# Building the first output block's FFN weights moved from the first attention tile to the end of the attention phase, with new homes for its codes, one-hots and PSUM banks

A Trainium2 kernel in raw Bass, reviewed for correctness before it was run.

## The reference

~~~python
import numpy as np
import jax
import jax.numpy as jnp
def _softmax(x, axis=-1):
    return jax.nn.softmax(x, axis=axis)
def _gelu(x):
    return jax.nn.gelu(x, approximate=True)
def _silu(x):
    return jax.nn.silu(x)
def _sigmoid(x):
    return jax.nn.sigmoid(x)
def _layernorm(x, axis=-1, eps=1e-05):
    m = jnp.mean(x, axis=axis, keepdims=True)
    v = jnp.var(x, axis=axis, keepdims=True)
    return (x - m) / jnp.sqrt(v + eps)
def _scatter_add(tgt, idx, src, axis=0):
    return tgt.at[idx].add(src)
def _segment_sum(src, seg, n):
    return jax.ops.segment_sum(src, seg, n)
kernel_name = 'mk_xattn_ffn_d1_seqx_r2_bb4165'
def setup_inputs(seed: int=0):
    np.random.seed(seed)
    _w = jnp.asarray
    def _rec_inputs():
        import jax
        import jax.numpy as jnp
        _rk = jax.random.key(seed)
        x = -0.000125 + 0.9999 * jax.random.normal(jax.random.fold_in(_rk, 1), (2, 1024, 2048), jnp.float32)
        _lenS = 1024 - jax.random.randint(jax.random.fold_in(_rk, 7), (2,), 0, max(1, 1024 // 4) + 1, jnp.int32)
        _lenS2 = 2048 - jax.random.randint(jax.random.fold_in(_rk, 8), (2,), 0, max(1, 2048 // 4) + 1, jnp.int32)
        _ctx_4096P = jax.random.normal(jax.random.fold_in(_rk, 11), (2, 16, 2048), jnp.float32)
        _ctx_4096c = jax.random.dirichlet(jax.random.fold_in(_rk, 511), 0.3 * jnp.ones((16,), jnp.float32), (2, 2048))
        _ctx_4096t = jnp.einsum('bsk,bkd->bsd', _ctx_4096c, _ctx_4096P)
        _ctx_4096t = _ctx_4096t * jax.lax.rsqrt(jnp.mean(jnp.square(_ctx_4096t)) + 1e-12) * 0.953939
        ctx_4096 = -5.72187e-05 + 0.999849 * (_ctx_4096t + 0.3 * jax.random.normal(jax.random.fold_in(_rk, 611), (2, 2048, 2048), jnp.float32))
        return (x, ctx_4096)
    x, ctx_4096 = _rec_inputs()
    def _L0_xattn_setup():
        import jax, jax.numpy as jnp
        import numpy as np
        QMIN = 0.0
        QMAX = 255.0
        def fake_quant(x, scale, zp):
            s = scale.reshape(())
            z = zp.reshape(())
            q = jnp.clip(jnp.round(x / s + z), QMIN, QMAX)
            return (q - z) * s
        key = jax.random.key(seed)
        k1, k2 = jax.random.split(key)
        B, M, K, N = (4, 1024, 2048, 2048)
        x1 = jax.random.normal(k1, (B, M, K), dtype=jnp.float32)
        x2 = jax.random.normal(k2, (B, K, N), dtype=jnp.float32)
        x1_scale = jnp.full((1,), 8.0 / 255.0, dtype=jnp.float32)
        x1_zp = jnp.full((1,), 128.0, dtype=jnp.float32)
        x2_scale = jnp.full((1,), 8.0 / 255.0, dtype=jnp.float32)
        x2_zp = jnp.full((1,), 128.0, dtype=jnp.float32)
        return {'x1': x1, 'x2': x2, 'x1_scale': x1_scale, 'x1_zp': x1_zp, 'x2_scale': x2_scale, 'x2_zp': x2_zp}
    _L0_xattn_all = _L0_xattn_setup()
    _L0_xattn_in = {k: v for k, v in _L0_xattn_all.items() if k in ('x1_scale', 'x1_zp', 'x2_scale', 'x2_zp')}
    del _L0_xattn_all
    def _L0_ffn_setup():
        import jax, jax.numpy as jnp
        import numpy as np
        IN_F = 2048
        OUT_F = 2048
        C = 32
        NCL = 32
        SUB = IN_F // C
        CLS = OUT_F // NCL
        SIGMA = 10.0
        THRESH = 0.5
        def _expand(codes, codebooks):
            w = codebooks[jnp.arange(codes.shape[0])[:, None], codes]
            return jnp.transpose(w, (1, 0, 2)).reshape(codes.shape[1], -1)
        key = jax.random.key(seed)
        ks = jax.random.split(key, 6)
        x = jax.random.normal(ks[0], (4, 1024, IN_F), dtype=jnp.float32)
        codebooks = jax.random.normal(ks[1], (C, 128, SUB), dtype=jnp.float32) * 0.025
        centroids = jax.random.randint(ks[2], (NCL, C), 0, 128, dtype=jnp.int32)
        codes = jnp.repeat(centroids, CLS, axis=0)
        n_pert = max(1, round(0.25 * C))
        psel = jax.random.randint(ks[3], (OUT_F, n_pert), 0, C, dtype=jnp.int32)
        prep = jax.random.randint(ks[4], (OUT_F, n_pert), 0, 128, dtype=jnp.int32)
        rows = jnp.arange(OUT_F)[:, None]
        codes = codes.at[rows, psel].set(prep)
        bound = 1.0 / np.sqrt(IN_F)
        bias = jax.random.uniform(ks[5], (OUT_F,), dtype=jnp.float32, minval=-bound, maxval=bound)
        ln_weight = jnp.ones((NCL,), dtype=jnp.float32) * SIGMA
        return {'x': x, 'codebooks': codebooks, 'bias': bias, 'ln_weight': ln_weight, 'codes': codes.T.astype(jnp.int32), 'centroids': centroids.T.astype(jnp.int32)}
    _L0_ffn_all = _L0_ffn_setup()
    _L0_ffn_in = {k: v for k, v in _L0_ffn_all.items() if k in ('codebooks', 'bias', 'ln_weight', 'codes', 'centroids')}
    del _L0_ffn_all
    return {'x': x, 'ctx_4096': ctx_4096, 'L0_xattn_x1_scale': _L0_xattn_in['x1_scale'], 'L0_xattn_x1_zp': _L0_xattn_in['x1_zp'], 'L0_xattn_x2_scale': _L0_xattn_in['x2_scale'], 'L0_xattn_x2_zp': _L0_xattn_in['x2_zp'], 'L0_ffn_codebooks': _L0_ffn_in['codebooks'], 'L0_ffn_bias': _L0_ffn_in['bias'], 'L0_ffn_ln_weight': _L0_ffn_in['ln_weight'], 'L0_ffn_codes': _L0_ffn_in['codes'], 'L0_ffn_centroids': _L0_ffn_in['centroids']}
def reference(x, ctx_4096, L0_xattn_x1_scale, L0_xattn_x1_zp, L0_xattn_x2_scale, L0_xattn_x2_zp, L0_ffn_codebooks, L0_ffn_bias, L0_ffn_ln_weight, L0_ffn_codes, L0_ffn_centroids):
    import jax
    import jax.numpy as jnp
    def _L0_xattn_ref(x1, x2, x1_scale, x1_zp, x2_scale, x2_zp):
        import jax, jax.numpy as jnp
        import numpy as np
        QMIN = 0.0
        QMAX = 255.0
        def fake_quant(x, scale, zp):
            s = scale.reshape(())
            z = zp.reshape(())
            q = jnp.clip(jnp.round(x / s + z), QMIN, QMAX)
            return (q - z) * s
        q1 = fake_quant(x1, x1_scale, x1_zp)
        q2 = fake_quant(x2, x2_scale, x2_zp)
        return jnp.matmul(q1, q2)
    def _L0_ffn_ref(x, codebooks, bias, ln_weight, codes, centroids):
        import jax, jax.numpy as jnp
        import numpy as np
        IN_F = 2048
        OUT_F = 2048
        C = 32
        NCL = 32
        SUB = IN_F // C
        CLS = OUT_F // NCL
        SIGMA = 10.0
        THRESH = 0.5
        def _expand(codes, codebooks):
            w = codebooks[jnp.arange(codes.shape[0])[:, None], codes]
            return jnp.transpose(w, (1, 0, 2)).reshape(codes.shape[1], -1)
        shape = x.shape
        x2 = x.reshape(-1, shape[-1])
        cw = _expand(centroids, codebooks)
        dots = x2 @ cw.T
        mu = jnp.mean(dots, axis=-1, keepdims=True)
        var = jnp.var(dots, axis=-1, keepdims=True)
        dots = (dots - mu) * jax.lax.rsqrt(var + 1e-05) * ln_weight
        soft = jax.nn.softmax(dots, axis=-1)
        m = soft > THRESH
        qmask = jnp.any(m, axis=-1)
        cmask = jnp.any(m, axis=0)
        kmask = jnp.repeat(cmask, CLS)
        W = _expand(codes, codebooks)
        y = x2 @ W.T + bias
        y = y * (qmask[:, None] & kmask[None, :]).astype(y.dtype)
        return y.reshape(*shape[:-1], OUT_F)
    x = x + _L0_xattn_ref(_layernorm(x, axis=-1), ctx_4096, L0_xattn_x1_scale, L0_xattn_x1_zp, L0_xattn_x2_scale, L0_xattn_x2_zp)
    x = x + _L0_ffn_ref(_layernorm(x, axis=-1), L0_ffn_codebooks, L0_ffn_bias, L0_ffn_ln_weight, L0_ffn_codes, L0_ffn_centroids)
    return x
_drawn_inputs = setup_inputs
def setup_inputs(seed=0):
    import zlib
    import numpy as np
    out = dict(_drawn_inputs(seed))
    spreads = {'L0_ffn_ln_weight': (10.0, 0.6)}
    factors = {'L0_ffn_bias': 180.522}
    for name, (base, spread) in spreads.items():
        noise = np.random.default_rng([zlib.crc32(name.encode()), seed]).standard_normal(out[name].shape)
        drawn = base * np.exp(spread * noise) if base else spread * noise
        out[name] = jnp.asarray(drawn.astype(out[name].dtype))
    for name, factor in factors.items():
        out[name] = (out[name] * factor).astype(out[name].dtype)
    return out
~~~

## The kernel before

This version passed the check below.

Parts that the change does not touch are left out, as marked.

~~~python
from contextlib import ExitStack
import numpy as np
import concourse.bass as bass
from concourse import mybir
ALU = mybir.AluOpType
ACT = mybir.ActivationFunctionType
AX = mybir.AxisListType
F32 = mybir.dt.float32
F16 = mybir.dt.float16
U8 = mybir.dt.uint8
I32 = mybir.dt.int32
P = 128
NB = 512
EPS = 1e-5
X_SCALE = 256.0
W_TOP = 2.0 ** 14
TINY = 2.0 ** -100
def wait(engine, semaphore, value):
    if not (isinstance(value, int) and value <= 0):
        engine.wait_ge(semaphore, value)
class Tile:
    def __init__(self, t, half=None, odd=None):
# ... lines 23 to 25 left out
def xattn_ffn(nc, x, ctx, s1, z1, s2, z2, codebooks, bias, lnw, codes, centroids, out):
    B, S, D = x.shape
    K, N = ctx.shape[1], ctx.shape[2]
    C, J, SUB = codebooks.shape
    O = codes.shape[1]
    NCL = centroids.shape[1]
    T = B * S // P
    TB = T // B
    KP = K // (2 * P)
    KT = D // P
    OB = O // NB
    G = KT // 4
# ... lines 38 to 41 left out
    x1_dram = nc.dram_tensor("x1_spill", [T, P, D], F32).ap()
    xT_dram = nc.dram_tensor("x2T_spill", [T + 1, P, D], F32).ap()
    codes_dram = nc.dram_tensor("codes_u8", [OB, C, NB], U8).ap()
    cent_dram = nc.dram_tensor("centroids_u8", [C, NCL], U8).ap()
    with ExitStack() as es:
        def sb(name, shape, dt):
            return es.enter_context(nc.sbuf_tensor(name, shape, dt))
        def sem(name):
            return es.enter_context(nc.semaphore(name))
# ... lines 51 to 57 left out
        w0 = sb("w0", [P, KT, 2, NB], F16)
        q1 = sb("q1", [P, K], U8)
        cbh = sb("cbh", [P, C, SUB], F16)
        cbl = sb("cbl", [P, C, SUB], F16)
        id16 = sb("id16", [P, P], F16)
        id32 = sb("id32", [P, P], F32)
        cw = sb("cw", [P, KT, 2 * NCL], F16)
        scores = sb("scores", [P, T, NCL], F32)
        score_lo = sb("score_lo", [P, NCL], F32)
        tmask = sb("tmask", [P, T], F32)
        cmask = sb("cmask", [P, NCL], F32)
        lnw_b = sb("lnw_b", [P, NCL], F32)
        stats1 = sb("stats1", [P, 4, 6], F32)
        stats2 = sb("stats2", [P, 4, 6], F32)
        sv = sb("sv", [P, 32], F32)
        q2 = r_big[:, 0:KP * 2 * N].rearrange("p (k e n) -> p k e n", k=KP, e=2)
        c8 = r_big[:, KP * 2 * N:].bitcast(U8).rearrange("p (k e n) -> p k e n", k=KP, e=2)
        codes0 = r_big[:, 6 * 2 * N:8 * 2 * N].bitcast(U8)[:, 0:C * NB]
        xt = [r_x[:, 0:D], r_x[:, D:2 * D]]
        x1 = r_x1[:, :]
        x2 = r_x2[:, :]
        xT = r_xT[:, :].rearrange("p (v k t) -> p v k t", v=2, k=KT)
        stage = [region.rearrange("p (e n) -> p e n", e=2)
                 for region in (r_ctx[:, 0:N], r_ctx[:, N:2 * N], r_xT[:, :].bitcast(F32), r_x1[:, :])]
        q1T = [r_q1T[:, h * K:(h + 1) * K] for h in range(2)]
        cb32 = r_x1[:, :].rearrange("p (c s) -> p c s", c=C)
        codes32 = r_xT[0:C, :].bitcast(I32)
        cent32 = r_ctx[0:C, 0:NCL].bitcast(I32)
        codes8 = r_q1T[0:C, K:K + O // 2].bitcast(U8)
        cent8 = stats2[0:C, :, :].rearrange("p a b -> p (a b)").bitcast(U8)[:, 0:NCL]
        cent8_b = scores[:, :, :].rearrange("p a b -> p (a b)").bitcast(U8)[:, 0:C * NCL]
        cent_hot = r_q1T[:, K + O // 2:K + O // 2 + C * NCL]
        hot0 = [r_x2[:, h * NB:(h + 1) * NB].bitcast(F16) for h in range(2)]
        w123 = r_big[:, :].rearrange("p (w n) -> p w n", n=2 * NB)
        xo = [r_x[:, h * 3 * NB:(h + 1) * 3 * NB] for h in range(2)]
        y_u = r_x[:, 6 * NB:7 * NB]
        y_v = r_x[:, 7 * NB:8 * NB]
        bias_b = r_x1[:, :]
        xTin = [r_ctx[:, h * D:(h + 1) * D].bitcast(F16).rearrange("p (v k t) -> p v k t", v=2, k=KT)
                for h in range(2)]
        hot = [r_q1T[:, h * 2 * NB:(h + 1) * 2 * NB] for h in range(2)]
        code_g = [region.bitcast(U8) for region in (r_q1T[:, K:2 * K], r_xT[:, 0:D])]
        sm = [r_x2[:, h * T * NCL:(h + 1) * T * NCL].rearrange("p (t k) -> p t k", t=T) for h in range(3)]
        sm_col = [r_x2[:, 3 * T * NCL + h * T:3 * T * NCL + (h + 1) * T] for h in range(4)]
        def col(i, n=1):
            return sv[:, i:i + n]
        s1_c, s2_c, z1_c, z2_c = col(0), col(1), col(2), col(3)
        rs, ss, nz1, nz2 = col(4, 2), col(6), col(7), col(8)
        rs_pm, xs_pm = col(9, 2), col(11, 2)
        eps_c, mhalf, lane = col(13), col(14), col(15)
        wmax, wscale, winv = col(16), col(17), col(18)
        mv1, mv2 = col(19, 2), col(21, 2)
# ... lines 110 to 113 left out
        credits = sb("credits", [P, 4], F32)
        wpow = sb("wpow", [P, 2], F32)
        half_c = sb("half_c", [P, T], F32)
        ps = es.enter_context(nc.psum_tensor("ps", [P, 8, NB], F32))
        q_ps = ps[:, 4, :].bitcast(F16).rearrange("p (k t) -> p k t", k=KP)
        x_ps = [ps[:, 5, :], ps[:, 6, :]]
        s_ps = ps[:, 7, :]
        cw_ps = ps[:, 0:2, :].rearrange("p a b -> p (a b)").rearrange("p (k n) -> p k n", k=KT)
        w_ps = [ps[:, 4:6, :], ps[:, 6:8, :]]
        consts_loaded = sem("consts_loaded")
        cb_loaded = sem("cb_loaded")
        codes_loaded = sem("codes_loaded")
        cent_loaded = sem("cent_loaded")
        codes8_ready = sem("codes8_ready")
        cent8_ready = sem("cent8_ready")
        codes_stored = sem("codes_stored")
        cent_stored = sem("cent_stored")
        codes0_loaded = sem("codes0_loaded")
        cent_b_loaded = sem("cent_b_loaded")
        pool_consts = sem("pool_consts")
# ... lines 134 to 138 left out
        w_all = sem("w_absmax_all")
        w_scaled = sem("w_scale_steps")
        cbh_ready = sem("cbh_ready")
        cbl_ready = sem("cbl_ready")
        cent_hot_ready = sem("cent_hot_ready")
        cw_done = sem("cw_done")
        cw_ready = sem("cw_ready")
        hot0_ready = sem("hot0_ready")
        w0_built = sem("w0_built")
        w0_dve = sem("w0_drained_dve")
        w0_act = sem("w0_drained_act")
        x_loaded = [[sem(f"x_{half}_loaded_{parity}") for half in ("left", "right")] for parity in ("even", "odd")]
        ctx_loaded = [sem(f"ctx_stage{i}_loaded") for i in range(4)]
        c8_ready = sem("c8_ready")
        q2_act = sem("q2_by_act")
        q2_dve = sem("q2_by_dve")
        q2_used = sem("q2_used")
        st1_done = sem("stats1_done")
        mv1_ready = sem("mv1_ready")
        ln1_var, ln1_rstd, ln1_scale, ln1_prod, ln1_ready = [
# ... lines 159 to 188 left out
        xT_loaded = [sem("xT_loaded_even"), sem("xT_loaded_odd")]
        xo_loaded = [sem("xo_loaded_even"), sem("xo_loaded_odd")]
        y_done = sem("y_done")
        y_biased = sem("y_biased")
        y_early = sem("y_biased_first_tiles")
        y_masked = sem("y_masked")
        out_ready = sem("out_ready")
        out_stored = [sem("out_stored_even"), sem("out_stored_odd")]
        block = es.enter_context(nc.Block())
        CHUNKS = [[0, 1, 2], [3, 4, 5], [6, 7, 8], [9, 10, 11], [12, 13], [14, 15], [], []]
        def stage_of(b, k, h):
            if b == 0:
                return k % 2 * 2 + h, k // 2 + 1
            return h, k + (KP // 2 + 1)
        def q2_by_dve(b, k, h):
            return h == 0 if b else k == KP - 1
        HALVES = [(b, k, h) for b in range(B) for k in range(KP) for h in range(2)]
        def q2_wait(engine, b, k, h):
            dve = q2_by_dve(b, k, h)
            upto = HALVES[:HALVES.index((b, k, h)) + 1]
            engine.wait_ge(q2_dve if dve else q2_act, sum(q2_by_dve(*i) == dve for i in upto))
        def q2_free(engine, k):
            if k < KP - 2:
                engine.wait_ge(q2_used, k + 1)
            else:
                engine.wait_ge(main_done, 4 * TB)
        def walk(engine, tile, first, last):
            pairs = (last - first + 1) // 2
            with engine.Fori(0, pairs) as i:
# ... lines 218 to 220 left out
        def _(sp):
# ... lines 222 to 224 left out
            def load_ctx(b, k, h):
                if b == 0:
                    wait(sp, c8_ready, (k - 2) * 2 + h + 1 if k >= 2 else 0)
                else:
                    first = isinstance(k, int) and k == 0
                    sp.wait_ge(c8_ready, (KP - 2) * 2 + h + 1 if first else (KP + k - 1) * 2 + h + 1)
                i = stage_of(b, k, h)[0]
                sp.dma_start(stage[i], ctx_v[b][k, h]).then_inc(ctx_loaded[i], 16)
            load_x(Tile(0), 0)
            load_x(Tile(0), 1)
            for c, src in ((s1_c, s1), (s2_c, s2), (z1_c, z1), (z2_c, z2), (lnw_b[:, :], lnw)):
                sp.dma_start(c, src.partition_broadcast(P)).then_inc(consts_loaded, 16)
            sp.dma_start(codes32, codes).then_inc(codes_loaded, 16)
            sp.dma_start(cent32, centroids).then_inc(cent_loaded, 16)
            sp.dma_start(cb32, codebooks.rearrange("c j s -> j c s")).then_inc(cb_loaded, 16)
            sp.wait_ge(codes8_ready, 1)
            sp.dma_start(codes_dram.rearrange("b c n -> c b n"),
                         codes8.rearrange("c (b n) -> c b n", b=OB)).then_inc(codes_stored, 16)
            sp.wait_ge(cent8_ready, 1)
            sp.dma_start(cent_dram, cent8).then_inc(cent_stored, 16)
            load_ctx(0, 0, 0)
            load_ctx(0, 0, 1)
            sp.wait_ge(cent_stored, 16)
            sp.dma_start(cent8_b, cent_dram.rearrange("c k -> (c k)").partition_broadcast(P)).then_inc(cent_b_loaded, 16)
            sp.wait_ge(codes_stored, 16)
            sp.dma_start(codes0, codes_dram[0].rearrange("c n -> (c n)").partition_broadcast(P)).then_inc(codes0_loaded, 16)
            for k in range(1, KP):
                load_ctx(0, k, 0)
                if k == 1:
                    sp.wait_ge(cbl_ready, 1)
                load_ctx(0, k, 1)
                if k == 2:
                    load_x(Tile(1), 0)
                    load_x(Tile(1), 1)
            def halves(t, more_x, at_once):
                for h in range(2):
                    sp.wait_ge(x1_written, t.t * 4 + (2 * h + 2))
                    if more_x:
                        load_x(Tile(t.t + 2, t.half + 1, t.odd), h)
                    store_x1(t, h)
                    if h == int(at_once) and not (isinstance(t.t, int) and t.t == 0):
                        store_xT(t, -1)
            def tile(t, more_ctx=False, more_x=True, at_once=False):
# ... lines 268 to 271 left out
            def store_x1(t, h):
                cols = slice(h * D // 2, (h + 1) * D // 2)
                sp.dma_start(x1_dram[t.t][:, cols], x1[:, cols]).then_inc(x1_stored, 16)
            def load_xT(t):
                sp.dma_start(r_ctx[:, t.odd * D:(t.odd + 1) * D], xT_dram[t.t + 1]).then_inc(xT_loaded[t.odd], 16)
            def load_codes(g):
                odd = g.odd
                wait(sp, hot_ready, (g.t - 1) * 4)
                sp.dma_start(code_g[odd], codes_dram.rearrange("b (g c) n -> (b g) (c n)", c=8)[g.t + 4]
                             .partition_broadcast(P)).then_inc(group_loaded[odd], 16)
            def store_xT(t, d):
                sp.wait_ge(lo_ready, (t.t + d) * 4 + 4)
                sp.dma_start(xT_dram[t.t + (d + 1)], r_xT[:, :].bitcast(F32)).then_inc(xT_stored, 16)
            tile(Tile(0), more_ctx=True, at_once=True)
            walk(sp, lambda t: tile(t, more_ctx=True), 1, 6)
            tile(Tile(7), more_ctx=True, at_once=True)
            tile(Tile(8), at_once=True)
            walk(sp, lambda t: tile(t), 9, 12)
            tile(Tile(13))
            sp.wait_ge(c8_ready, 2 * KP * B)
            sp.wait_ge(xT_stored, 16 * 13)
            load_xT(Tile(0))
            load_xT(Tile(1))
            tile(Tile(14), more_x=False)
            tile(Tile(15), more_x=False)
            sp.wait_ge(main_done, 4 * T)
            load_codes(Tile(0))
            sp.wait_ge(y_done, 1)
            load_xT(Tile(2))
            store_xT(Tile(15), 0)
            sp.wait_ge(xT_stored, 16 * T)
            sp.wait_ge(score_done, T)
            load_codes(Tile(1))
            sp.wait_ge(x1_stored, 32 * T)
            sp.wait_ge(x2_ready, T)
            sp.dma_start(bias_b, bias.partition_broadcast(P)).then_inc(bias_loaded, 16)
            def load_x1(t, stored, blocks):
                wait(sp, out_stored[t.odd], stored)
                sp.dma_start(xo[t.odd][:, 0:len(blocks) * NB],
                             x1_dram[t.t][:, blocks[0] * NB:(blocks[-1] + 1) * NB]).then_inc(xo_loaded[t.odd], 16)
            def step2(t, products, stored, blocks, group=None):
                if group is not None:
                    load_codes(group)
                sp.wait_ge(y_done, products)
                load_xT(t)
                load_x1(t, stored, blocks)
            def store(t, n_out, blocks):
                for n, ob in enumerate(blocks):
                    sp.wait_ge(out_ready, n_out + n + 1)
                    sp.dma_start(out_v[t.t][:, ob * NB:(ob + 1) * NB], xo[t.odd][:, n * NB:(n + 1) * NB]).then_inc(out_stored[t.odd], 16)
            load_x1(Tile(0), 0, [0])
            load_x1(Tile(1), 0, [0])
            sp.wait_ge(y_done, 2)
            load_xT(Tile(3))
            for t in (2, 3):
                store(Tile(t - 2), t - 2, [0])
                load_x1(Tile(t), 16, [0])
            store(Tile(2), 2, [0])
            with sp.Fori(0, 5) as i:
                for j in range(2):
                    t = Tile(i * 2 + (4 + j), i + 2, j)
                    step2(t, t.t - 1, t.half * 16, [0], group=Tile(i * 2 + (2 + j), 0, j))
# ... lines 334 to 351 left out
        def _(pool):
# ... lines 353 to 364 left out
            def ln1(t):
# ... lines 366 to 369 left out
                pool.wait_ge(ln1_rstd, t.t + 1)
                wait(pool, q1_ready, t.t)
                nc.gpsimd.tensor_tensor(ab1[:, 0:2], r1.to_broadcast([P, 2]), rs_pm, ALU.mult).then_inc(ln1_scale, 1)
                pool.wait_ge(ln1_scale, t.t + 1)
# ... lines 374 to 376 left out
            def ln2(t):
# ... lines 378 to 381 left out
                pool.wait_ge(ln2_rstd, t.t + 1)
                wait(pool, x2_ready, t.t)
                nc.gpsimd.tensor_tensor(ab2[:, 0:2], r2.to_broadcast([P, 2]), xs_pm, ALU.mult).then_inc(ln2_scale, 1)
                pool.wait_ge(ln2_scale, t.t + 1)
# ... lines 386 to 405 left out
        def _(act):
            def quantise(t):
                act.wait_ge(x_loaded[t.odd][0], t.half * 16 + 16)
                act.wait_ge(x_loaded[t.odd][1], t.half * 16 + 16)
                act.wait_ge(ln1_ready, t.t + 1)
                wait(act, q1_turned, t.t)
                nc.scalar.activation(q1[:, :], xt[t.odd], ACT.Identity, bias=ab1[:, 2:3],
                                     scale=ab1[:, 0:1]).then_inc(q1_ready, 1)
            def drain_q1T(t):
                act.wait_ge(q1_turned, t.t + 1)
                wait(act, main_done, t.t * 4 - 4)
                nc.scalar.activation(q1T[t.odd], ps[:, 4, :].bitcast(U8), ACT.Identity, bias=nz1).then_inc(q1T_ready, 1)
            def normalise(t):
                act.wait_ge(ln2_ready, t.t + 1)
                nc.scalar.activation(x2, x1, ACT.Identity, bias=ab2[:, 2:3], scale=ab2[:, 0:1]).then_inc(x2_ready, 1)
            def drain_hi(t, g):
                act.wait_ge(x2_turned, t.t * 4 + (g + 1))
                if g == 0:
                    wait(act, xT_stored, t.t * 16)
                nc.scalar.activation(xT[:, 0, 4 * g:4 * g + 4, :], x_ps[g % 2].rearrange("p (k t) -> p k t", k=4),
                                     ACT.Copy).then_inc(hi_ready, 1)
            def widen(b, k, h):
                act.wait_ge(c8_ready, (b * KP + k) * 2 + h + 1)
                if b == 0 and k == 6 and h == 0:
                    act.wait_ge(hot0_ready, KT)
                if b == 1:
                    q2_free(act, k)
                cols = slice(h * N // 2, (h + 1) * N // 2)
                nc.scalar.activation(q2[:, k, :, cols], c8[:, k, :, cols], ACT.Identity, bias=nz2).then_inc(q2_act, 1)
            act.wait_ge(id32_ready, 1)
            nc.scalar.activation(id16[:, :], id32[:, :], ACT.Copy).then_inc(id16_ready, 1)
            act.wait_ge(scalars, 4)
            quantise(Tile(0))
            act.wait_ge(cbl_ready, 1)
            drain_q1T(Tile(0))
            act.wait_ge(cw_done, 1)
            nc.scalar.activation(cw[:, :, :], cw_ps, ACT.Copy).then_inc(cw_ready, 1)
            for k in range(KP):
                for h in range(2):
                    if not q2_by_dve(0, k, h):
                        widen(0, k, h)
                for w in CHUNKS[k]:
                    if w % 2:
                        act.wait_ge(w0_built, w + 1)
                        nc.scalar.activation(w0[:, w, :, :], w_ps[1], ACT.Copy).then_inc(w0_act, 1)
                if k == 4:
                    quantise(Tile(1))
            act.wait_ge(codes_stored, 16)
            act.wait_ge(cw_done, 1)
            drain_q1T(Tile(1))
            def tile(t, last=False):
                before = Tile(t.t - 1, None if isinstance(t.t, int) else 0, 1 - t.odd)
                normalise(before)
                drain_hi(before, 0)
                drain_hi(before, 1)
                if not last:
                    quantise(Tile(t.t + 1, t.half + t.odd, 1 - t.odd))
                drain_hi(before, 2)
                drain_hi(before, 3)
                if not last:
                    drain_q1T(Tile(t.t + 1, t.half + t.odd, 1 - t.odd))
            tile(Tile(1))
# ... lines 468 to 485 left out
            widen(1, *mine[7])
            drain_hi(Tile(7), 0)
            drain_hi(Tile(7), 1)
            quantise(Tile(9))
            drain_hi(Tile(7), 2)
            drain_hi(Tile(7), 3)
            drain_q1T(Tile(9))
            walk(act, tile, 9, 14)
            tile(Tile(15), last=True)
            normalise(Tile(15))
            for g in range(G):
                drain_hi(Tile(15), g)
            act.wait_ge(soft_shifted, 1)
            nc.scalar.activation(sm[0], sm[1], ACT.Exp).then_inc(soft_exp, 1)
            act.wait_ge(main_done, 4 * T)
            with act.Fori(0, 3) as i:
                for w in range(KT):
                    act.wait_ge(w_built, i * 16 + (w + 1))
                    nc.scalar.copy(act_fence[:, w % 4:w % 4 + 1], eps_c)
                    nc.scalar.activation(w123[:, bass.ds(i * 16 + w, 1), :].rearrange("p a n -> p (a n)"),
                                         w_ps[w % 2].rearrange("p a n -> p (a n)"),
                                         ACT.Copy).then_inc(w_drained, 1)
        @block.tensor
        def _(pe):
            def turn_q1(t):
                pe.wait_ge(q1_ready, t.t + 1)
                wait(pe, q1T_ready, t.t)
                pairs = q1[:, :].bitcast(F16)
                for k in range(KP):
# ... lines 515 to 536 left out
            USUAL = ((1, 7), (2, 7), (3, 4), (3, 7))
            LATE = ((2, 3), (3, 2), (3, 5), (4, 0))
            def tile(t, last=False, steps=USUAL):
                before = Tile(t.t - 1, 0, 1 - t.odd)
                pe.wait_ge(q1T_ready, t.t + 1)
                for n in range(4):
                    wait(pe, x1_written, t.t * 4 + (n - 3))
                    for k in range(KP):
                        if (n, k) == steps[0]:
# ... lines 546 to 559 left out
            def tile_by_pairs(t, groups, between, ready):
                pe.wait_ge(q1T_ready, t.t + 1)
                for group in groups:
                    for n in range(4):
                        between(group[0], n)
                        if group[0] == 0:
                            wait(pe, x1_written, t.t * 4 + (n - 3))
                        for k in group:
                            if n % 2 == 0:
# ... lines 569 to 573 left out
                    if t.t == TB - 1 and group[-1] < KP - 1:
                        mm.then_inc(q2_used, len(group))
            def build(w, c, banks, one_hot, signal):
                for v, cb in ((0, cbh), (1, cbl)):
                    for e in range(2):
# ... lines 579 to 585 left out
            pe.wait_ge(cent_hot_ready, 1)
            for k in range(KT):
                for v, cb in ((0, cbh), (1, cbl)):
                    for e in range(2):
                        mm = pe.matmul(cw_ps[e * SUB:(e + 1) * SUB, k, v * NCL:(v + 1) * NCL], cb[:, 2 * k + e, :],
                                       cent_hot[:, (2 * k + e) * NCL:(2 * k + e + 1) * NCL], start=True, stop=True,
                                       skip_group_check=True)
            mm.then_inc(cw_done, 1)
            def between_0(k, n):
                if n > 0:
                    return
                for w in CHUNKS[k]:
                    pe.wait_ge(hot0_ready, w + 1)
                    if w == 0:
                        pe.wait_ge(q1T_ready, 1)
                    if w >= 2:
                        pe.wait_ge(w0_act if w % 2 else w0_dve, w // 2)
                    build(w, w, w_ps[w % 2], hot0[w % 2], w0_built)
                if k == 0:
                    pe.wait_ge(cw_ready, 1)
                if k == 6:
                    pe.wait_ge(w0_dve, KT // 2)
                    pe.wait_ge(w0_act, KT // 2)
                    turn_q1(Tile(1))
            tile_by_pairs(Tile(0), [[k] for k in range(KP)], between_0, lambda k, h: q2_wait(pe, 0, k, h))
            tile(Tile(1), steps=LATE)
            walk(pe, tile, 2, 5)
            tile(Tile(6))
            def between_7(k, n):
                if (k, n) == (4, 0):
                    turn_x2(Tile(6), 0)
                    turn_x2(Tile(6), 1)
                if (k, n) == (6, 0):
                    turn_x2(Tile(6), 2)
                    turn_x2(Tile(6), 3)
                    turn_q1(Tile(8))
            tile_by_pairs(Tile(7), [[0], [1], [2], [3], [4], [5], [6, 7]], between_7, lambda k, h: None)
            score(Tile(6))
            def between_8(k, n):
# ... lines 625 to 630 left out
                if (k, n) == (6, 2):
                    turn_q1(Tile(9))
            tile_by_pairs(Tile(8), [[0, 1, 2, 3], [4], [5], [6, 7]], between_8, lambda k, h: q2_wait(pe, 1, k, h))
            score(Tile(7))
            tile(Tile(9), steps=LATE)
            walk(pe, tile, 10, 13)
            tile(Tile(14))
            tile(Tile(15), last=True)
            def y_block(xin, w, bank, before_k=None):
                for k in range(KT):
                    if before_k is not None:
                        before_k(k)
                    pe.matmul(ps[:, bank, :], xin[:, 0, k, :], w(k, 0), start=(k == 0), stop=False)
                    pe.matmul(ps[:, bank, :], xin[:, 0, k, :], w(k, 1), start=False, stop=False)
                    mm = pe.matmul(ps[:, bank, :], xin[:, 1, k, :], w(k, 0), start=False, stop=(k == KT - 1))
                mm.then_inc(y_done, 1)
            def w0_part(k, v):
                return w0[:, k, v, :]
            def last_turns(k):
                if k == 12:
                    turn_x2(Tile(15), 0)
                    turn_x2(Tile(15), 1)
                if k == 15:
                    turn_x2(Tile(15), 2)
                    turn_x2(Tile(15), 3)
            def last_score(k):
                if k == 2:
                    score(Tile(15))
            pe.wait_ge(xT_loaded[0], 16)
            pe.wait_ge(x1_written, 4 * T - 1)
            y_block(xTin[0], w0_part, 2, last_turns)
            pe.wait_ge(xT_loaded[1], 16)
            pe.wait_ge(x1_written, 4 * T)
            y_block(xTin[1], w0_part, 3, last_score)
            pe.wait_ge(score_kept, T)
            with pe.Fori(0, 3) as i:
                for j in range(4):
                    t = Tile(i * 4 + (2 + j), i * 2 + (2 + j) // 2, j % 2)
                    pe.wait_ge(xT_loaded[t.odd], t.half * 16 + 16)
                    pe.wait_ge(y_biased, t.t - 1)
                    def between(k, i=i, j=j):
                        if k < 6 or k % 3:
                            return
                        c = k // 3 - 2
                        pe.wait_ge(hot_ready, i * 16 + (4 * j + c + 1))
                        pe.wait_ge(w_drained, i * 16 + (4 * j + c + 1))
                        build(None, 4 * j + c, w_ps[c % 2], hot[c % 2], w_built)
                    y_block(xTin[t.odd], w0_part, t.odd, between)
            for t in (Tile(14), Tile(15)):
                pe.wait_ge(xT_loaded[t.odd], 16 * 8)
                pe.wait_ge(y_biased, t.t - 1)
                y_block(xTin[t.odd], w0_part, t.odd)
            pe.wait_ge(w_drained, 2 + 3 * KT)
            with pe.Fori(0, T // 2) as i:
                for j in range(2):
# ... lines 686 to 691 left out
        def _(dve):
# ... lines 693 to 701 left out
            def quantise_ctx(b, k, h):
                i, n = stage_of(b, k, h)
                dve.wait_ge(ctx_loaded[i], n * 16)
                if b == 1:
                    if isinstance(k, int):
                        q2_wait(dve, 0, k, h)
                    else:
                        dve.wait_ge(q2_act, k * 2 + (h + 1))
# ... lines 710 to 712 left out
            def residual(t, n):
                cols = slice(n * NB, (n + 1) * NB)
                dve.wait_ge(main_done, t.t * 4 + (n + 1))
                if n == 0:
                    wait(dve, x1_stored, t.t * 32)
                    wait(dve, x2_ready, t.t)
                nc.vector.scalar_tensor_tensor(x1[:, cols], ps[:, n, :], ss, xt[t.odd][:, cols],
                                               ALU.mult, ALU.add).then_inc(x1_written, 1)
                dve.wait_ge(x1_written, t.t * 4 + (n + 1))
                bn = nc.vector.bn_stats(stats2[:, n, :], x1[:, cols])
                if n == 3:
# ... lines 724 to 726 left out
                    nc.vector.bn_aggr(mv2, stats2[:, :, :]).then_inc(mv2_ready, 1)
            def drain_lo(t, g):
                dve.wait_ge(hi_ready, t.t * 4 + (g + 1))
                nc.vector.tensor_tensor(xT[:, 1, 4 * g:4 * g + 4, :], x_ps[g % 2].rearrange("p (k t) -> p k t", k=4),
# ... lines 731 to 737 left out
            def widen(b, k, h):
                dve.wait_ge(c8_ready, (b * KP + k) * 2 + h + 1)
                if b == 1:
                    q2_free(dve, k)
                cols = slice(h * N // 2, (h + 1) * N // 2)
                nc.vector.tensor_scalar(q2[:, k, :, cols], c8[:, k, :, cols], nz2, None, ALU.add).then_inc(q2_dve, 1)
            dve.wait_ge(consts_loaded, 16 * 5)
            nc.vector.reciprocal(rs, sv[:, 0:2]).then_inc(scalars, 1)
            nc.vector.tensor_tensor(ss, s1_c, s2_c, ALU.mult)
            nc.vector.tensor_scalar(sv[:, 7:9], sv[:, 2:4], -1.0, None, ALU.mult).then_inc(scalars, 1)
            dve.wait_ge(scalars, 2)
            nc.vector.tensor_copy(rs_pm[:, 0:1], rs[:, 0:1]).then_inc(scalars, 1)
            nc.vector.tensor_scalar(rs_pm[:, 1:2], rs[:, 0:1], -1.0, None, ALU.mult).then_inc(scalars, 1)
            dve.wait_ge(codes_loaded, 16)
            nc.vector.tensor_copy(codes8, codes32).then_inc(codes8_ready, 1)
# ... lines 753 to 757 left out
            dve.wait_ge(w_all, 1)
            nc.vector.tensor_scalar(wpow[:, 1:2], wmax, TINY, None, ALU.max).then_inc(w_scaled, 1)
            dve.wait_ge(w_scaled, 1)
            nc.vector.tensor_scalar(wpow[:, 0:1].bitcast(I32), wpow[:, 1:2].bitcast(I32), 0x7F800000, None,
# ... lines 762 to 765 left out
            dve.wait_ge(w_scaled, 3)
            nc.vector.tensor_scalar(wscale, wpow[:, 1:2], W_TOP, None, ALU.mult).then_inc(w_scaled, 1)
            dve.wait_ge(w_scaled, 4)
            nc.vector.tensor_scalar(cbh[:, :, :], cb32, wscale, None, ALU.mult).then_inc(cbh_ready, 1)
            dve.wait_ge(cbh_ready, 1)
            nc.vector.scalar_tensor_tensor(cbl[:, :, :].rearrange("p c s -> p (c s)"), r_x1[:, :], wscale,
                                           cbh[:, :, :].rearrange("p c s -> p (c s)"),
                                           ALU.mult, ALU.subtract).then_inc(cbl_ready, 1)
            dve.wait_ge(cent_b_loaded, 16)
            dve.wait_ge(pool_consts, 1)
            nc.vector.tensor_scalar(cent_hot, cent8_b, lane, None, ALU.is_equal).then_inc(cent_hot_ready, 1)
            for k in range(KP):
                quantise_ctx(0, k, 0)
                quantise_ctx(0, k, 1)
                for w in CHUNKS[k]:
                    dve.wait_ge(codes0_loaded, 16)
                    wait(dve, w0_built, w - 1)
                    nc.vector.tensor_scalar(hot0[w % 2], codes0[:, 2 * w * NB:(2 * w + 2) * NB], lane, None,
                                            ALU.is_equal).then_inc(hot0_ready, 1)
                    if w >= 1 and w % 2:
                        drain_w0 = w - 1
                        dve.wait_ge(w0_built, drain_w0 + 1)
                        nc.vector.tensor_copy(w0[:, drain_w0, :, :], w_ps[0]).then_inc(w0_dve, 1)
                if k == 4:
                    bn1(Tile(1))
            widen(0, 7, 0)
            widen(0, 7, 1)
            dve.wait_ge(c8_ready, 2 * KP)
            for n in range(4):
                residual(Tile(0), n)
            quantise_ctx(1, 0, 0)
            quantise_ctx(1, 0, 1)
            def tile(t, more_ctx=False, last=False):
                before = Tile(t.t - 1, 0, 1 - t.odd)
                if not last:
                    bn1(Tile(t.t + 1, t.half + t.odd, 1 - t.odd))
                residual(t, 0)
                drain_lo(before, 0)
                drain_lo(before, 1)
                if more_ctx:
# ... lines 806 to 832 left out
            widen(1, 7, 0)
            keep_score(Tile(6))
            for g in range(G):
                drain_lo(Tile(7), g)
            for n in range(4):
                residual(Tile(8), n)
            keep_score(Tile(7))
            walk(dve, lambda t: tile(t), 9, 14)
            tile(Tile(15), last=True)
            for g in range(G):
                drain_lo(Tile(15), g)
            keep_score(Tile(15))
            for i, credited in enumerate((w_drained, w_drained, y_biased, y_biased)):
                nc.vector.memset(credits[:, i:i + 1], 0.0).then_inc(credited, 1)
            def hot_chunk(w):
                cols = slice(2 * (w % 4) * NB, (2 * (w % 4) + 2) * NB)
                nc.vector.tensor_scalar(hot[w % 2], code_g[w // 4 % 2][:, cols], lane, None,
                                        ALU.is_equal).then_inc(hot_ready, 1)
            def first_hots():
                dve.wait_ge(group_loaded[0], 16)
# ... lines 853 to 883 left out
            def finish(t, n_done, ob, n, bank, early=False):
                cols = slice(n * NB, (n + 1) * NB)
                token = tmask[:, t.t:t.t + 1] if isinstance(t.t, int) else tmask[:, bass.ds(t.t, 1)]
                kc = NCL // OB
                dve.wait_ge(y_done, n_done + 1)
                nc.vector.scalar_tensor_tensor(y_u, ps[:, bank, :], winv, bias_b[:, ob * NB:(ob + 1) * NB],
                                               ALU.mult, ALU.add).then_inc(y_early if early else y_biased, 1)
                dve.wait_ge(y_early if early else y_biased, n_done + 1)
                nc.vector.scalar_tensor_tensor(
                    y_v.rearrange("p (k o) -> p k o", k=kc), y_u.rearrange("p (k o) -> p k o", k=kc), token,
# ... lines 894 to 900 left out
            for t in (Tile(0), Tile(1)):
                write(t, t.t, 16, finish(t, t.t, 0, 0, 2 + t.odd, early=True))
            def four_tiles(i, last=False):
                for j in range(4):
                    for c in range(4):
# ... lines 906 to 926 left out
_INS = ["x", "ctx_4096", "L0_xattn_x1_scale", "L0_xattn_x1_zp", "L0_xattn_x2_scale", "L0_xattn_x2_zp",
        "L0_ffn_codebooks", "L0_ffn_bias", "L0_ffn_ln_weight", "L0_ffn_codes", "L0_ffn_centroids"]
def kernel(**inputs):
# ... lines 930 to 933 left out
    for name in _INS:
        a = np.ascontiguousarray(inputs[name])
        arrays[f"in_{name}"] = a
        args.append(nc.dram_tensor(f"in_{name}", a.shape, mybir.dt.from_np(a.dtype), kind="ExternalInput").ap())
    shape = np.shape(inputs["x"])
    args.append(nc.dram_tensor("out_0", shape, F32, kind="ExternalOutput").ap())
# ... lines 940 to 943 left out
~~~

## The change

The weights of the first output block (`w0`) are no longer expanded during attention tile 0. They are now built chunk by chunk inside the first FFN product, with chunk `k + 2` built on TensorE just ahead of the product step `k`. The broadcast codes and the one-hot buffers move into the `c8` region of `r_big`, which is free once the second batch's context has been widened. PSUM pairs 0–1 and 3–4 serve the builds, ScalarE does all the drains, and the last tile's transposes and score are interleaved with them.

~~~diff
--- before.py
+++ after.py
@@ -71,9 +71,10 @@
         stats2 = sb("stats2", [P, 4, 6], F32)
         sv = sb("sv", [P, 32], F32)
         q2 = r_big[:, 0:KP * 2 * N].rearrange("p (k e n) -> p k e n", k=KP, e=2)
         c8 = r_big[:, KP * 2 * N:].bitcast(U8).rearrange("p (k e n) -> p k e n", k=KP, e=2)
-        codes0 = r_big[:, 6 * 2 * N:8 * 2 * N].bitcast(U8)[:, 0:C * NB]
+        codes0 = r_big[:, KP * 2 * N:KP * 2 * N + C * NB // 2].bitcast(U8)
+        hot0 = [r_big[:, KP * 2 * N + C * NB // 2 + h * 2 * NB:][:, 0:2 * NB] for h in range(2)]
         xt = [r_x[:, 0:D], r_x[:, D:2 * D]]
         x1 = r_x1[:, :]
         x2 = r_x2[:, :]
         xT = r_xT[:, :].rearrange("p (v k t) -> p v k t", v=2, k=KT)
@@ -86,9 +87,8 @@
         codes8 = r_q1T[0:C, K:K + O // 2].bitcast(U8)
         cent8 = stats2[0:C, :, :].rearrange("p a b -> p (a b)").bitcast(U8)[:, 0:NCL]
         cent8_b = scores[:, :, :].rearrange("p a b -> p (a b)").bitcast(U8)[:, 0:C * NCL]
         cent_hot = r_q1T[:, K + O // 2:K + O // 2 + C * NCL]
-        hot0 = [r_x2[:, h * NB:(h + 1) * NB].bitcast(F16) for h in range(2)]
         w123 = r_big[:, :].rearrange("p (w n) -> p w n", n=2 * NB)
         xo = [r_x[:, h * 3 * NB:(h + 1) * 3 * NB] for h in range(2)]
         y_u = r_x[:, 6 * NB:7 * NB]
         y_v = r_x[:, 7 * NB:8 * NB]
@@ -119,8 +119,9 @@
         x_ps = [ps[:, 5, :], ps[:, 6, :]]
         s_ps = ps[:, 7, :]
         cw_ps = ps[:, 0:2, :].rearrange("p a b -> p (a b)").rearrange("p (k n) -> p k n", k=KT)
         w_ps = [ps[:, 4:6, :], ps[:, 6:8, :]]
+        w0_ps = [ps[:, 0:2, :], ps[:, 3:5, :]]
         consts_loaded = sem("consts_loaded")
         cb_loaded = sem("cb_loaded")
         codes_loaded = sem("codes_loaded")
         cent_loaded = sem("cent_loaded")
@@ -144,10 +145,9 @@
         cw_done = sem("cw_done")
         cw_ready = sem("cw_ready")
         hot0_ready = sem("hot0_ready")
         w0_built = sem("w0_built")
-        w0_dve = sem("w0_drained_dve")
-        w0_act = sem("w0_drained_act")
+        w0_drained = sem("w0_drained")
         x_loaded = [[sem(f"x_{half}_loaded_{parity}") for half in ("left", "right")] for parity in ("even", "odd")]
         ctx_loaded = [sem(f"ctx_stage{i}_loaded") for i in range(4)]
         c8_ready = sem("c8_ready")
         q2_act = sem("q2_by_act")
@@ -194,9 +194,8 @@
         y_masked = sem("y_masked")
         out_ready = sem("out_ready")
         out_stored = [sem("out_stored_even"), sem("out_stored_odd")]
         block = es.enter_context(nc.Block())
-        CHUNKS = [[0, 1, 2], [3, 4, 5], [6, 7, 8], [9, 10, 11], [12, 13], [14, 15], [], []]
         def stage_of(b, k, h):
             if b == 0:
                 return k % 2 * 2 + h, k // 2 + 1
             return h, k + (KP // 2 + 1)
@@ -245,10 +244,8 @@
             load_ctx(0, 0, 0)
             load_ctx(0, 0, 1)
             sp.wait_ge(cent_stored, 16)
             sp.dma_start(cent8_b, cent_dram.rearrange("c k -> (c k)").partition_broadcast(P)).then_inc(cent_b_loaded, 16)
-            sp.wait_ge(codes_stored, 16)
-            sp.dma_start(codes0, codes_dram[0].rearrange("c n -> (c n)").partition_broadcast(P)).then_inc(codes0_loaded, 16)
             for k in range(1, KP):
                 load_ctx(0, k, 0)
                 if k == 1:
                     sp.wait_ge(cbl_ready, 1)
@@ -291,14 +288,16 @@
             sp.wait_ge(c8_ready, 2 * KP * B)
             sp.wait_ge(xT_stored, 16 * 13)
             load_xT(Tile(0))
             load_xT(Tile(1))
+            q2_wait(sp, 1, KP - 1, 0)
+            q2_wait(sp, 1, KP - 1, 1)
+            sp.wait_ge(codes_stored, 16)
+            sp.dma_start(codes0, codes_dram[0].rearrange("c n -> (c n)").partition_broadcast(P)).then_inc(codes0_loaded, 16)
             tile(Tile(14), more_x=False)
             tile(Tile(15), more_x=False)
             sp.wait_ge(main_done, 4 * T)
             load_codes(Tile(0))
-            sp.wait_ge(y_done, 1)
-            load_xT(Tile(2))
             store_xT(Tile(15), 0)
             sp.wait_ge(xT_stored, 16 * T)
             sp.wait_ge(score_done, T)
             load_codes(Tile(1))
@@ -320,8 +319,10 @@
                     sp.wait_ge(out_ready, n_out + n + 1)
                     sp.dma_start(out_v[t.t][:, ob * NB:(ob + 1) * NB], xo[t.odd][:, n * NB:(n + 1) * NB]).then_inc(out_stored[t.odd], 16)
             load_x1(Tile(0), 0, [0])
             load_x1(Tile(1), 0, [0])
+            sp.wait_ge(y_done, 1)
+            load_xT(Tile(2))
             sp.wait_ge(y_done, 2)
             load_xT(Tile(3))
             for t in (2, 3):
                 store(Tile(t - 2), t - 2, [0])
@@ -425,10 +426,8 @@
                 nc.scalar.activation(xT[:, 0, 4 * g:4 * g + 4, :], x_ps[g % 2].rearrange("p (k t) -> p k t", k=4),
                                      ACT.Copy).then_inc(hi_ready, 1)
             def widen(b, k, h):
                 act.wait_ge(c8_ready, (b * KP + k) * 2 + h + 1)
-                if b == 0 and k == 6 and h == 0:
-                    act.wait_ge(hot0_ready, KT)
                 if b == 1:
                     q2_free(act, k)
                 cols = slice(h * N // 2, (h + 1) * N // 2)
                 nc.scalar.activation(q2[:, k, :, cols], c8[:, k, :, cols], ACT.Identity, bias=nz2).then_inc(q2_act, 1)
@@ -443,12 +442,8 @@
             for k in range(KP):
                 for h in range(2):
                     if not q2_by_dve(0, k, h):
                         widen(0, k, h)
-                for w in CHUNKS[k]:
-                    if w % 2:
-                        act.wait_ge(w0_built, w + 1)
-                        nc.scalar.activation(w0[:, w, :, :], w_ps[1], ACT.Copy).then_inc(w0_act, 1)
                 if k == 4:
                     quantise(Tile(1))
             act.wait_ge(codes_stored, 16)
             act.wait_ge(cw_done, 1)
@@ -491,11 +486,21 @@
             drain_hi(Tile(7), 3)
             drain_q1T(Tile(9))
             walk(act, tile, 9, 14)
             tile(Tile(15), last=True)
+            def drain_w0(first, last):
+                for c in range(first, last + 1):
+                    act.wait_ge(w0_built, c + 1)
+                    nc.scalar.activation(w0[:, c, :, :], w0_ps[c % 2], ACT.Copy).then_inc(w0_drained, 1)
+            drain_w0(0, 3)
             normalise(Tile(15))
-            for g in range(G):
-                drain_hi(Tile(15), g)
+            drain_w0(4, 8)
+            drain_hi(Tile(15), 0)
+            drain_hi(Tile(15), 1)
+            drain_w0(9, 11)
+            drain_hi(Tile(15), 2)
+            drain_hi(Tile(15), 3)
+            drain_w0(12, 15)
             act.wait_ge(soft_shifted, 1)
             nc.scalar.activation(sm[0], sm[1], ACT.Exp).then_inc(soft_exp, 1)
             act.wait_ge(main_done, 4 * T)
             with act.Fori(0, 3) as i:
@@ -593,20 +598,11 @@
             mm.then_inc(cw_done, 1)
             def between_0(k, n):
                 if n > 0:
                     return
-                for w in CHUNKS[k]:
-                    pe.wait_ge(hot0_ready, w + 1)
-                    if w == 0:
-                        pe.wait_ge(q1T_ready, 1)
-                    if w >= 2:
-                        pe.wait_ge(w0_act if w % 2 else w0_dve, w // 2)
-                    build(w, w, w_ps[w % 2], hot0[w % 2], w0_built)
                 if k == 0:
                     pe.wait_ge(cw_ready, 1)
                 if k == 6:
-                    pe.wait_ge(w0_dve, KT // 2)
-                    pe.wait_ge(w0_act, KT // 2)
                     turn_q1(Tile(1))
             tile_by_pairs(Tile(0), [[k] for k in range(KP)], between_0, lambda k, h: q2_wait(pe, 0, k, h))
             tile(Tile(1), steps=LATE)
             walk(pe, tile, 2, 5)
@@ -645,24 +641,33 @@
                     mm = pe.matmul(ps[:, bank, :], xin[:, 1, k, :], w(k, 0), start=False, stop=(k == KT - 1))
                 mm.then_inc(y_done, 1)
             def w0_part(k, v):
                 return w0[:, k, v, :]
-            def last_turns(k):
-                if k == 12:
+            def build_w0(k):
+                for c in range(0 if k == 0 else k + 2, min(k + 3, KT)):
+                    pe.wait_ge(hot0_ready, c + 1)
+                    if c == 0:
+                        pe.wait_ge(x1_written, 4 * T - 2)
+                    if c == 1:
+                        pe.wait_ge(x1_written, 4 * T)
+                        pe.wait_ge(q1T_ready, T)
+                    if c >= 2:
+                        pe.wait_ge(w0_drained, c - 1)
+                    build(c, c, w0_ps[c % 2], hot0[c % 2], w0_built)
+                if k == 6:
                     turn_x2(Tile(15), 0)
                     turn_x2(Tile(15), 1)
-                if k == 15:
+                if k == 9:
                     turn_x2(Tile(15), 2)
                     turn_x2(Tile(15), 3)
-            def last_score(k):
-                if k == 2:
+                if k == 13:
                     score(Tile(15))
+                pe.wait_ge(w0_drained, k + 1)
             pe.wait_ge(xT_loaded[0], 16)
             pe.wait_ge(x1_written, 4 * T - 1)
-            y_block(xTin[0], w0_part, 2, last_turns)
+            y_block(xTin[0], w0_part, 2, build_w0)
             pe.wait_ge(xT_loaded[1], 16)
-            pe.wait_ge(x1_written, 4 * T)
-            y_block(xTin[1], w0_part, 3, last_score)
+            y_block(xTin[1], w0_part, 3)
             pe.wait_ge(score_kept, T)
             with pe.Fori(0, 3) as i:
                 for j in range(4):
                     t = Tile(i * 4 + (2 + j), i * 2 + (2 + j) // 2, j % 2)
@@ -776,17 +781,8 @@
             nc.vector.tensor_scalar(cent_hot, cent8_b, lane, None, ALU.is_equal).then_inc(cent_hot_ready, 1)
             for k in range(KP):
                 quantise_ctx(0, k, 0)
                 quantise_ctx(0, k, 1)
-                for w in CHUNKS[k]:
-                    dve.wait_ge(codes0_loaded, 16)
-                    wait(dve, w0_built, w - 1)
-                    nc.vector.tensor_scalar(hot0[w % 2], codes0[:, 2 * w * NB:(2 * w + 2) * NB], lane, None,
-                                            ALU.is_equal).then_inc(hot0_ready, 1)
-                    if w >= 1 and w % 2:
-                        drain_w0 = w - 1
-                        dve.wait_ge(w0_built, drain_w0 + 1)
-                        nc.vector.tensor_copy(w0[:, drain_w0, :, :], w_ps[0]).then_inc(w0_dve, 1)
                 if k == 4:
                     bn1(Tile(1))
             widen(0, 7, 0)
             widen(0, 7, 1)
@@ -838,10 +834,21 @@
                 residual(Tile(8), n)
             keep_score(Tile(7))
             walk(dve, lambda t: tile(t), 9, 14)
             tile(Tile(15), last=True)
-            for g in range(G):
-                drain_lo(Tile(15), g)
+            def hots0(first, last):
+                for c in range(first, last + 1):
+                    wait(dve, w0_built, c - 1)
+                    nc.vector.tensor_scalar(hot0[c % 2], codes0[:, 2 * c * NB:(2 * c + 2) * NB], lane, None,
+                                            ALU.is_equal).then_inc(hot0_ready, 1)
+            dve.wait_ge(codes0_loaded, 16)
+            hots0(0, 8)
+            drain_lo(Tile(15), 0)
+            drain_lo(Tile(15), 1)
+            hots0(9, 11)
+            drain_lo(Tile(15), 2)
+            drain_lo(Tile(15), 3)
+            hots0(12, 15)
             keep_score(Tile(15))
             for i, credited in enumerate((w_drained, w_drained, y_biased, y_biased)):
                 nc.vector.memset(credits[:, i:i + 1], 0.0).then_inc(credited, 1)
             def hot_chunk(w):
~~~

## The check

The check is the build for the chip, then a run in the instruction-level simulator with its race detector on. The run must end, and the outputs must be finite and agree with the reference within bounds. The ways it can end:

A. it passes
B. a data race: two accesses to the same memory (SBUF, PSUM or DRAM) that nothing orders, a PSUM bank conflict among them
C. a semaphore race: a wait that different increments can meet, or an increment or clear that is not ordered with a wait and can change what the wait sees
D. deadlock or hang: instructions wait on each other for ever, whether the build finds the cycle, the simulator stops, or the run times out
E. NaN or inf turns up in an output or on the way
F. wrong values: finite, but they differ from the reference by more than the check allows
G. a read of memory that was never written or still holds another tile's data, or an access out of bounds
H. the build refuses the kernel: no space, an operand or instruction that the hardware rules do not allow, or a check of the builder such as low-precision accumulation
I. the chip stops the program with an error

## The review, before the run

**Regions.** `r_big` holds 49152 fp16 per partition: `q2` takes 0–32767 and `c8` the rest, 2048 fp16 per `k`. The new `codes0` spans 32768–40959 (16384 bytes, `C * NB`), which is `c8` k = 0–3. The two `hot0` buffers span 40960–43007, which is k = 4. Neither touches `q2`, which PE reads until tile 15.

**Last readers of `c8`.** SP issues the `codes0` DMA after `q2_wait(sp, 1, KP - 1, 0)` and `(…, 1)`. With `q2_by_dve`, these are `q2_dve >= 2 + 8 = 10` and `q2_act >= 14 + 8 = 22`, so every widen has finished. DVE's first `hot0` write follows `codes0_loaded`, so it inherits both orderings. `codes_stored` is still waited on before `codes_dram` is read. SP issues this DMA before `tile(Tile(14))`, so nothing at the tail can hold it up.

**Next writer.** `w123[32..47]` covers `codes0` and `hot0`. ScalarE reaches it only after `drain_w0(12, 15)`. The chain is DVE read, `hot0_ready`, PE build, `w0_built` 16, ACT.

**PSUM.** `w0_ps` uses banks 0,1 and 3,4, and the product accumulates in bank 2. Bank 2 is freed by `x1_written >= 63`. Banks 0,1 need 62. Bank 3 needs 64 and bank 4 needs `q1T_ready >= 16`; both are waited on at `c == 1`. Transposes use 5,6 and the score uses 7. No start flag falls in the open bank-2 group. The second product uses bank 3 after `w0_drained >= 16` at k = 15. In the later loop, bank 4 is free by that same wait, and 5–7 by `score_kept`.

**Counts.** At k = 0, PE builds c = 0, 1, 2; after that c = k + 2, ending with 15 at k = 13. That is 16 builds, 16 one-hots and 16 drains (4 + 5 + 3 + 4). Bank reuse waits `w0_drained >= c - 1`, so drain c − 2 has finished. One-hot reuse waits `w0_built >= c - 1`, so build c − 2 has finished. Product step k waits `w0_drained >= k + 1`. Each of the three semaphores has one incrementing engine.

**Deadlock: the least trusted place.** Three in-order engines interleave three chains.
- ACT's `normalise(Tile(15))` comes after drains 0–3, which need build 3 at k = 1. Pool's part needs only the residual that DVE finished in tile 15.
- At k = 6, PE does build 8 and then turns x2 groups 0,1. ACT drains 4–8 (build 8 has been issued) and then does `drain_hi` 0,1. DVE has done one-hots 0–8 (the last needs `w0_built` 7) and then `drain_lo` 0,1.
- At k = 7, build 9 needs one-hot 9, which follows those lo drains.
- At k = 9, build 11 precedes turns 2,3. ACT needs drain 11 before `drain_hi` 2,3, and DVE does one-hots 9–11 before `drain_lo` 2,3.
- At k = 10, one-hot 12 is available. At k = 13, `score(Tile(15))` needs all lo drains, which are done before one-hot 12.

No cycle appears. `drain_hi(Tile(15), 0)` also needs `xT_stored >= 240`. SP supplies it in `tile(Tile(15))`, before any tail wait.

**SP reordering.** `store_xT(Tile(15), 0)` no longer sits behind `y_done`. `load_xT(Tile(2))` overwrites `r_ctx[:, 0:D]` and still waits `y_done >= 1`. The waits ahead of it (`main_done`, `lo_ready`, `xT_stored`, `score_done`, `x1_stored`, `x2_ready`) need nothing past k = 13 and do not need `load_xT(Tile(2))`. `load_codes(Tile(1))` still follows `score_done` and `xT_stored`.

**Removed waits.** The widen of k = 6 waited on one-hots only because `codes0` lay in `q2`. `turn_q1(Tile(1))` waited on w0 drains because the builds shared banks 4–7 with the transposes and the score. PE still waits `cw_ready` before banks 0,1. ACT still waits `codes_stored` and `cw_done` before overwriting `q1T[1]`. `r_x2` has no visible user before `normalise(Tile(0))`.

**Numerics and shapes.** Chunk shapes and fp16 dtypes are unchanged. Each one-hot product selects one fp16 value, so using ScalarE for every drain changes nothing. `build` and `turn_x2` are partly hidden but called as before.

Chances: A 0.88, B 0.04, C 0.01, D 0.03, E 0.005, F 0.015, G 0.01, H 0.005, I 0.005.

Forecast: A

## The result

The version passed the check.

## Which parts matter

Each of these was run through the same check:

- the change without its part at lines 249 to 300 (from `sp.wait_ge(codes_stored, 16)`) of the kernel before: failed with a data race ("RaceCondition: Single-core race (core 0) / WRITE(r_big) without proper synchronization with prior op WRITE(r_big) that updates codes0_loaded to 16, but this WRITE only waited on codes0_loaded >= 0. The prior op is SDMA packets on HWDGE queue of SP (qSPDynamicHW) engines 0,1,2,3,4,5,6,7,8,9,10,11,12,13,14,15 (#15 on engine 0). / Prior Instruction I-71 :  SP DMACopy wait:S[codes_stored]>=16 out=[dt.uint8@r_big_set+65536:[[98304, 128], [1, 16384]]] in=[dt.uint8@codes_u8_set:[[0, 128], [1, 16384]]] queue=qSPDynamicHW mode=Copy oob_is_err=True cce_op=AluOpTyp")

## Why

**The new home of `codes0` and `hot0`.** `r_big` has 49152 fp16 per partition, and `c8` starts at `KP * 2 * N` = 32768, which is byte 65536. `codes0` covers 32768–40959 (`c8` k = 0–3) and `hot0` covers 40960–43007 (k = 4). This memory is in use from the first quantised context until the second batch's context has been widened, so the load has to come after that.

The new code issues the DMA late on SP, behind `sp.wait_ge(c8_ready, 2 * KP * B)` and the two `q2_wait(sp, 1, KP - 1, …)` calls. Those ask for `q2_dve` 10 (2 + 8) and `q2_act` 22 (14 + 8), the full totals, so every write and every read of `c8` is over. DVE's first one-hot follows `dve.wait_ge(codes0_loaded, 16)`.

The run with the SP part left out shows that the old place of the load does not work with the new address. There the early DMA stays, but now aims at `c8`. (The same part also holds the removal of `load_xT(Tile(2))` from its old place.) The change has also removed DVE's early wait on `codes0_loaded`, but that wait stood after `quantise_ctx(0, 0, 0)` and `quantise_ctx(0, 0, 1)`, so it would not have ordered those two. The detector reports a write to `r_big` that "only waited on codes0_loaded >= 0" against the SP DMA at `dt.uint8@r_big_set+65536`. The text is cut before it names the second writer; `quantise_ctx`, which fills `c8`, is the likely one.

That run does not show which of the late waits is necessary. `c8_ready` alone covers the writers of `c8`, not the widens that read it. `sp.wait_ge(xT_stored, 16 * 13)` may already imply those widens through the earlier tiles. Dropping the `q2_wait` lines was not run.

**PSUM.** Builds alternate between banks 0,1 and 3,4 while the first product accumulates in bank 2. `x1_written` at `4 * T - 2` frees banks 0–1, `4 * T - 1` frees bank 2, and `4 * T` frees bank 3. `pe.wait_ge(q1T_ready, T)` frees bank 4 from the last turned `q1`. Reuse of a pair waits `w0_drained >= c - 1`, that is, drain c − 2 done. The second product starts in bank 3 only after `pe.wait_ge(w0_drained, k + 1)` has asked for 16 at k = 15. The `4 * T` wait at `c == 1` looks to be implied already by `hot0_ready`: DVE makes its one-hots after `tile(Tile(15), last=True)`, and each residual waits for its own `x1_written` before DVE goes on. Dropping that wait was not run.

**Three engines in step.** In code order, PE at k = 6 does build 8 and then turns groups 0 and 1. ACT does drains 4–8 and then `drain_hi` 0 and 1. DVE does `hots0(0, 8)` and then `drain_lo` 0 and 1.

Build 9 at k = 7 needs one-hot 9, which DVE makes after those two `drain_lo` calls. They need `drain_hi`, which needs turns that PE has already issued. The same holds at k = 9 and k = 10 for groups 2 and 3.

The margin is one step. If the first turns stood at k = 7, PE would wait in build 9 for `hot0_ready` 10. DVE would wait in `drain_lo(Tile(15), 0)` for ACT, and ACT in `drain_hi` for turns behind build 9. The same stop follows from `hots0(0, 7)` in place of `hots0(0, 8)`: build 8 would then wait ahead of the turns. Neither was run.

**Counts.** There are 16 one-hots, 16 builds (0–2 at k = 0, then k + 2 up to 15) and 16 drains (4 + 5 + 3 + 4). Each semaphore has one incrementing engine. Product step k reads `w0[:, k]` only after `w0_drained` reaches k + 1.

**Not settled.** The one partial run bears on the SP part alone, and only its first failure is shown. The PSUM waits, the interleaving and the move of `load_xT(Tile(2))` rest on the pass and on reading.

## On a chip

The PSUM page says that two engines on the same bank and 32-partition quadrant at once raise `PSUM_COLLISION`; by the code, ACT's `drain_w0` reads and PE's writes are kept on different banks or ordered by `w0_built` and `w0_drained`, but no chip run is shown. Whether the move shortens the kernel is not measured by anything shown.

## The review in hindsight

The forecast was right. The step that decided it on memory was working out that `codes0` is `c8` k = 0–3 and `hot0` is k = 4, then showing that the DMA is issued only after `q2_dve` 10 and `q2_act` 22. The run without the SP part, with the early load left in place, failed on a race with the DMA that writes that region, from byte 65536 of `r_big`.

The step that decided it on hangs was walking PE, ACT and DVE through k = 6, 7, 9, 10 and 13 and placing each one-hot against the `drain_lo` calls. The review gave that place the least trust. The pass agrees with its conclusion, though no partial run tests it. No flaw in the argument is shown by these runs.

## What to carry to other kernels

When a scratch buffer that is used after another phase moves into memory that this phase owns, move its load to after that phase's last access, reads and writes both, order it there with waits, and check which waits the old place relied on. Here the new address with the old, early load was reported as a data race. List the removed waits next to the moved writes, and check for every engine that writes the same bytes whether a wait orders it with the DMA. Keeping the old wait would not have been enough here: DVE reached it after the first two `quantise_ctx` calls, and codes loaded before the `c8` writes would have been overwritten by them.
